# A change to a kernel

A Trainium2 kernel in raw Bass. Each change is traced through the code before it is run; then its result is given, and at the end why.

## The inputs

From the reference program:

~~~python
kernel_name = 'mk_macaron_d1_jaxref_r8_90b18b'
~~~

The reference program's inputs, by name, type and shape:

~~~text
L0_attn_x: float32 [4, 1024, 128]
L0_attn_w_qkv: float32 [384, 128]
L0_attn_w_proj: float32 [128, 128]
L0_attn_b_proj: float32 [128]
L0_attn_rel_bias_table: float32 [32, 16]
L0_ffn_ln1_w: float32 [128]
L0_ffn_ln1_b: float32 [128]
L0_ffn_w_qkv: float32 [128, 384]
L0_ffn_w_proj: float32 [128, 128]
L0_ffn_ln2_w: float32 [128]
L0_ffn_ln2_b: float32 [128]
L0_ffn_gate_w: float32 [128, 8]
L0_ffn_gate_b: float32 [8]
L0_ffn_w1: float32 [8, 128, 512]
L0_ffn_w2: float32 [8, 512, 128]
~~~

## The kernel

This version passes the check below. Parts that the changes do not touch are left out, as marked.

~~~python
from contextlib import ExitStack
import numpy as np
import concourse.bass as bass
from concourse import mybir
F32 = mybir.dt.float32
BF16 = mybir.dt.bfloat16
I32 = mybir.dt.int32
ALU = mybir.AluOpType
ACT = mybir.ActivationFunctionType
AX = mybir.AxisListType
P = 128
B, N, C, H = 4, 1024, 128, 16
# ... lines 13 to 15 left out
KT = N // P
HALF = 512
# ... lines 18 to 20 left out
FAR_STEPS = KT // 2
FAR_ROWS = 3 * FAR_STEPS
# ... lines 23 to 28 left out
E, HID = 8, 4 * C
MT = 2 * KT + E
# ... lines 31 to 34 left out
STRIP_AT = 3 * P
# ... lines 36 to 47 left out
UNIT_STEPS = 2 * KT
# ... lines 49 to 52 left out
STAGES = 3
BLOCKS = STAGES * B
UNITS = BLOCKS * QUADS
STEPS = UNITS * UNIT_STEPS
# ... lines 57 to 96 stand in the diff
SPLIT_SINCE, STORE_SINCE = 5, 9
STATS_AHEAD, NORM_AHEAD = 9, 7
PROJECTS = FIRST + sorted([key for key in OUTPUTS if key not in FIRST], key=lambda key: project_step(*key))
CUTS = 8
QUIET = (0, 1, 2, 6, 7)
STRIP_CUTS = 4
NEAR_STEPS = [8 * w + 5 for w in (WINDOWS - 1, WINDOWS + 2, WINDOWS + 5, WINDOWS + 7)]
# ... lines 104 to 110 stand in the diff
    def sem(self, name):
        self.used += 1
        return self.pool[self.used - 1]
def build(nc, x, out, w, consts):
    with ExitStack() as ctx:
        def sb(name, shape, dt=F32):
            return ctx.enter_context(nc.sbuf_tensor(name, shape, dt))
        def dram(name, shape, dt=F32):
            return nc.dram_tensor(name, shape, dt, kind="Internal").ap()
        k = Core()
        k.w, k.consts, k.sb = w, consts, sb
        k.pool = [ctx.enter_context(nc.semaphore(f"signal{i}")) for i in range(SEMAPHORES)]
        k.used = 0
        k.x = sb("x_tokens", [P, TILES, C])
# ... lines 125 to 131 left out
        k.q_dram = dram("q_parts", [B, PARTS * D, H, N], BF16)
        k.k_dram = dram("k_parts", [B, PARTS * D, H, N], BF16)
        k.max_dram = dram("neg_max", [16, 3, P], BF16)
        k.far_dram = dram("far_rows", [FAR_ROWS, H, N], BF16)
        k.strip_dram = dram("bias_by_rel", [H, RELS], BF16)
        k.window = dram("bias_window", [QUADS, WINDOW, NEAR_SET], BF16)
        k.strips = dram("bias_strips", [H, P, STRIP], BF16)
        k.cuts = dram("bias_cuts", [QUADS, P, NEAR * NEAR_SET], BF16)
# ... lines 140 to 147 stand in the diff
    def put(*what):
        place[what] = len(place)
    for m in range(FIRST_MAX):
        put("max", 0, m)
# ... lines 152 to 158 left out
def taken_places():
# ... lines 160 to 162 left out
    for key in FIRST:
        for what in ("p_turn", "p_q", "p_k", "p_v"):
            put(what, *key)
    for step in range(LAST_STEP):
# ... lines 167 to 170 left out
        for n, b, trip in DOWN_STEPS.get(step, ()):
# ... lines 172 to 175 left out
        for n, b, h in OUTPUTS:
            since = step - output_step(n, b, h)
            if since == 1:
                put("o_project", n, b, h)
            if since in (8, 9) and n != 1:
                put(("o_norm", "o_gate")[since - 8], n, b, h)
# ... lines 182 to 185 left out
        for n, b in SETS:
            if step == route_step(n, b) + 3:
                put("r_count", n, b)
            for trip in range(trips(n, b)):
                since = step - trip_step(n, b, trip)
                if since == 0:
                    put("m_turn", n, b, trip)
                if since == 1:
                    for r in range(SLOTS):
                        put("m_hidden", n, b, trip, r)
    return place
def stages(nc, k, x, out):
    c, w = k.consts, k.w
    staged = [k.sem(f"a_staged{p}") for p in range(STAGED)]
    strips_in = [k.sem(f"a_strips_in{p}") for p in range(2)]
    near_in = [k.sem(f"a_near_in{p}") for p in range(2)]
    near_cut, near_set, near_kept = k.sem("near_cut"), k.sem("near_set"), k.sem("near_kept")
    sheared = [k.sem(f"sheared{quad}") for quad in range(QUADS)]
    strips_cut, ident_ready = k.sem("strips_cut"), k.sem("ident_ready")
    filled, drained, far_added, row_maxed = k.sem("filled"), k.sem("drained"), k.sem("far_added"), k.sem("row_maxed")
    max_turned = k.sem("max_turned")
    max_parts, max_out, max_rows = k.sem("max_parts"), k.sem("max_out"), k.sem("max_rows")
    max_chain, scored, taken, pv = k.sem("max_chain"), k.sem("scored"), k.sem("taken"), k.sem("pv")
    heads_sb, heads_recips, heads_normed = k.sem("heads_sb"), k.sem("heads_recips"), k.sem("heads_normed")
    heads_out, heads_in, sums_in, recips_out = (k.sem(s) for s in ("heads_out", "heads_in", "sums_in", "recips_out"))
    weights_in, chain = k.sem("weights_in"), k.sem("pool_chain")
    first_in, tables_in, x_in, ones_in, bank_ready = (k.sem(s) for s in ("first_in", "tables_in", "x_in", "ones_in", "bank_ready"))
    scaled = k.sem("scaled")
    zeros_ready, steps_ready, window_ready, far_ready = (k.sem(s) for s in ("zeros", "steps", "window", "far"))
    window_mm, bias_mm, bias_sb, bias_chain = (k.sem(s) for s in ("window_mm", "bias_mm", "bias_sb", "bias_chain"))
    zeroed, steps_in, by_rel, stored = k.sem("zeroed"), k.sem("steps_in"), k.sem("by_rel"), k.sem("stored")
    p_bn, p_stats, p_normed, p_split, p_stored = (k.sem(f"p_{s}") for s in ("bn", "stats", "normed", "split", "stored"))
    o_added, o_kept, o_bn, o_stats, o_normed = (k.sem(f"o_{s}") for s in ("added", "kept", "bn", "stats", "normed"))
    last_begun, last_scaled = k.sem("last_begun"), k.sem("last_scaled")
# ... lines 220 to 226 stand in the diff
    probs = k.sb("probs", [P, 3 * 4, HALF])
    heads_t = k.sb("heads_t", [P, HALF])
    values, recips = k.sb("values", [P, HALF]), k.sb("weight_recips", [P, HALF])
# ... lines 230 to 242 left out
    zeros = strips[0][:, :, :].rearrange("p j c -> p (j c)").bitcast(F32)[:, 0:MT // 2 * C]
# ... lines 244 to 257 left out
    w_qkv = {False: k.sb("w_qkv_ffn", [P, 3, C]), True: k.sb("w_qkv_mid", [P, 3, C])}
    w_proj = {False: k.sb("w_proj_ffn", [P, C]), True: k.sb("w_proj_mid", [P, C])}
    aff1, aff2 = k.sb("ln1_affine", [P, 2]), k.sb("ln2_affine", [P, 2])
    b_proj = k.sb("b_proj", [P, C])
    gate_w, gate_b = k.sb("gate_w", [P, E]), k.sb("gate_b", [P, E])
# ... lines 263 to 265 left out
    yn = k.sb("p_yn", [P, 4, C])
# ... lines 267 to 270 left out
    attended = k.sb("o_attended", [P, 4, C])
    z = k.sb("o_z", [P, 4, C])
    z_bn6, z_mv, z_rstd = k.sb("o_bn6", [P, 4, 6]), k.sb("o_mean_var", [P, 4, 2]), k.sb("o_rstd", [P, 4])
    zn = k.sb("o_zn", [P, 2 * KT, C])
    zt = k.sb("o_znt", [P, HALF])
    gates, logits = k.sb("gates", [P, 2 * KT, E]), k.sb("logits", [P, 2 * KT, E])
    best, rank, hot = k.sb("best", [P, MT]), k.sb("rank", [P, 2 * KT, E]), k.sb("hot", [P, 2 * KT, E], BF16)
    counts = k.sb("counts", [P, (2 * KT + 1) * E])
# ... lines 279 to 286 stand in the diff
    y = [k.sb(f"m_y{p}", [P, SLOTS, C]) for p in range(2)]
    y_t = k.sb("m_yt", [P, SLOTS * P])
    w1 = [[k.sb(f"m_w1_{p}_{r}", [P, HID]) for r in range(SLOTS)] for p in range(2)]
    w2 = [[k.sb(f"m_w2_{p}_{r}", [P, 4, C]) for r in range(SLOTS)] for p in range(2)]
    hidden = [k.sb(f"m_hidden{r}", [P, HID]) for r in range(SLOTS)]
    expert_out = k.sb("m_out", [P, SLOTS, C])
    slots = [k.psum_all[:, 0:2, :], k.psum_all[:, 2:4, :]]
    taken_bank, heads_bank = k.psum[4:7], k.psum[7]
    reduced, seat = reduced_places(), taken_places()
    project_index = {key: i for i, key in enumerate(PROJECTS)}
    output_index = {key: i for i, key in enumerate(OUTPUTS)}
    ffn_index = {key: i for i, key in enumerate(key for key in OUTPUTS if key[0] != 1)}
    set_index = {key: i for i, key in enumerate(SETS)}
    scale_index = {key: i for i, key in enumerate(key for key in PROJECTS if key[0] != 1)}
    STORE_DMAS = len(Q_RUNS) + len(K_RUNS)
    WEIGHT_DMAS = 16
    def stage_of(u):
        return u // (B * QUADS)
    def is_mid(u):
        return stage_of(u) == 1
    def batch_of(u):
        return u // QUADS % B
    def trip_index(n, b, trip):
        return TRIP_KEYS.index((n, b, trip))
# ... lines 311 to 329 stand in the diff
        return probs[:, 0:3, :].bitcast(BF16).rearrange("p s (t c) -> p s t c", t=2), probs[:, 4:6, :]
    def group_tiles(b, h):
        return slice(b * KT + h * 4, b * KT + h * 4 + 4)
    def head_rows(s, count):
        return slice(s * HEAD_ROWS, s * HEAD_ROWS + count)
    def loads_before(u):
        return sum(6 if is_mid(v) else 4 for v in range(u % STAGED, u + 1, STAGED))
    stores_issued = [0]
    def load_first(sp):
        tokens = x.rearrange("b (t p) c -> p (b t) c", p=P)
        for dst, src in (
            (k.x[:, 0:4, :], tokens[:, 0:4, :]), (k.ident[:, :], c["ident"]), (aff1[:, :], w["ffn"]["ln1"]),
            (w_qkv[False][:, :, :], w["ffn"]["qkv"]), (k.x[:, 4:8, :], tokens[:, 4:8, :]),
# ... lines 343 to 347 left out
    def load_weights(sp):
        for dst, src in (
# ... lines 350 to 353 left out
            (tri[:, :], c["before"]), (down[:, :], c["down"].partition_broadcast(P)),
# ... lines 355 to 358 left out
    def load_others(sp):
        tokens = x.rearrange("b (t p) c -> p (b t) c", p=P)
        sp.dma_start(k.x[:, KT:, :], tokens[:, KT:, :]).then_inc(x_in, 16)
    def store_bias(sp):
# ... lines 363 to 378 left out
        sp.dma_start(k.strip_dram, bias_high).then_inc(by_rel, 16)
        sp.wait_ge(zeroed, 2 * 16)
        for e in range(FAR_STEPS):
# ... lines 382 to 389 stand in the diff
        if step < STEPS:
            sp.wait_ge(scored, seat["exp", step // UNIT_STEPS, step % UNIT_STEPS * 4] + 1)
    def load_unit(sp, u, piece):
        b, quad, p = batch_of(u), u % QUADS, u % STAGED
# ... lines 394 to 422 left out
    def shear_near(sp, quad, piece):
        run, p = NEAR // 16 * NEAR_SET, piece * 16
        sp.dma_start(k.cuts[quad].rearrange("p (o e) -> o p e", o=16)[:, p:p + 16],
                     bass.AP(k.window.tensor, (quad * WINDOW + WINDOW // 2 - MARGIN - p) * NEAR_SET,
# ... lines 427 to 445 left out
        at = (p + s * P // 2) % P
        sp.dma_start(dst[at:at + 32, s], src[p:p + 32, s]).then_inc(near_kept, 16)
    def store_parts(sp, n, b, h):
# ... lines 449 to 451 left out
        for t, dram, runs in ((0, k.q_dram, Q_RUNS), (1, k.k_dram, K_RUNS)):
            for first, count, source in runs:
                src = part[:, source, t, :]
                if len(src.shape) == 2:
                    src = src.unsqueeze(1).to_broadcast([P, count, HALF])
                sp.dma_start(dram[b, first * D:(first + count) * D, :, h * HALF:(h + 1) * HALF].rearrange(
# ... lines 458 to 466 left out
    def load_heads(sp, n, b, h):
        at, block = output_index[n, b, h], n * B + b
# ... lines 469 to 475 left out
    def store_recips(sp, n, b, h):
        at = output_index[n, b, h]
        sp.wait_ge(heads_recips, at + 1)
        sp.dma_start(k.recips[at % 2].rearrange("h (o c) -> (h o) c", o=P // H), sums[:, :]).then_inc(recips_out, 16)
    def load_recips(sp, n, b, h):
        at = output_index[n, b, h]
# ... lines 482 to 488 stand in the diff
            sp.wait_ge(taken, seat[("m_turn", *trip_key(done - 2))] + 1)
        sp.dma_start(y[done % 2][:, :, :], k.sorted[p].rearrange("(t p) c -> p t c", p=P)[
# ... lines 491 to 497 stand in the diff
            sp.wait_ge(routed, set_index[n, b] + 1)
            if done >= 2:
                sp.wait_ge(taken, seat[("m_hidden", *trip_key(done - 2), SLOTS - 1)] + 1)
        sp.dma_start(w1[done % 2][r][:, :], w["ffn"]["w1"][bass.ds(expert_of(sp, n, b, trip, r), 1), :, :].rearrange(
            "o p h -> p (o h)")).then_inc(w1_in[done % 2], 16)
    def load_w2(sp, n, b, trip, r):
        done = trip_index(n, b, trip)
        if r == 0:
            sp.wait_ge(routed, set_index[n, b] + 1)
            if done >= 2:
                sp.wait_ge(taken, seat[("m_down", *trip_key(done - 2))] + 1)
        sp.dma_start(w2[done % 2][r][:, :, :], w["ffn"]["w2"][bass.ds(expert_of(sp, n, b, trip, r), 1), :, :].rearrange(
# ... lines 510 to 532 stand in the diff
            elif piece < QUADS * (CUTS + STRIP_CUTS):
                shear_strip(sp, piece - QUADS * CUTS)
        for quad in range(QUADS):
            since = step - NEAR_STEPS[quad]
            if -1 - CUT_LOADS <= since < -1:
                cut_near(sp, quad, since + 1 + CUT_LOADS)
            if 7 <= since < 15:
                keep_near(sp, quad, since - 7)
# ... lines 541 to 547 stand in the diff
                store_recips(sp, n, b, h)
            if since == (-2 if last else -3):
                load_recips(sp, n, b, h)
# ... lines 551 to 553 left out
        for n, b in SETS:
            first = trip_step(n, b, 0)
            for i, since in enumerate(WEIGHT_LOADS):
                if step == route_step(n, b) + since:
                    (load_w1, load_w2)[i // SLOTS % 2](sp, n, b, i // (2 * SLOTS), i % SLOTS)
            for trip in range(2):
                if step == first - 3 + trip:
# ... lines 561 to 579 stand in the diff
        instruction.then_inc(chain, 1)
        pool.wait_ge(chain, links[0])
    def pool_near(pool, quad):
# ... lines 583 to 604 left out
    def pool_heads(pool, n, b, h):
        at = output_index[n, b, h]
        pool.wait_ge(heads_in, (at + 1) * 32)
        if at:
            pool.wait_ge(taken, seat[("o_project", *OUTPUTS[at - 1])] + 1)
        pool.tensor_tensor(ht[:, :], values[:, :], recips[:, :], op=ALU.mult).then_inc(heads_normed, 1)
    def to_power(pool, dst, var):
        link(pool, pool.tensor_scalar(moved_var[:, :], var, EPS, None, op0=ALU.add))
        link(pool, pool.tensor_tensor(dst, moved_var[:, :], k.minus_half[:, :], op=ALU.pow))
    def pool_scale(pool, n, b, h):
        at, group = project_index[n, b, h], group_tiles(b, h)
# ... lines 616 to 625 left out
        pool.tensor_tensor(scale, scale, rstd[:, group], op=ALU.mult).then_inc(scaled, 1)
        return scale
    def pool_norm(pool, n, b, h):
        at, first = project_index[n, b, h], group_tiles(b, h).start
# ... lines 630 to 632 left out
        if at:
            pool.wait_ge(taken, seat[("p_turn", *PROJECTS[at - 1])] + 1)
# ... lines 635 to 638 left out
    def pool_split(pool, n, b, h):
        at, (part, _) = project_index[n, b, h], split_tiles(n, b, h)
        pool.wait_ge(taken, seat["p_k", n, b, h] + 1)
        pool.wait_ge(p_stored, at * STORE_DMAS * 16)
        link(pool, pool.tensor_copy(part[:, 0, :, :], qk[:, :, :]))
        link(pool, pool.tensor_tensor(qk[:, :, :], qk[:, :, :], part[:, 0, :, :], op=ALU.subtract))
        link(pool, pool.tensor_copy(part[:, 1, :, :], qk[:, :, :]))
        pool.tensor_tensor(part[:, 2, :, :], qk[:, :, :], part[:, 1, :, :], op=ALU.subtract).then_inc(p_split, 1)
    def pool_add(pool, n, b, h):
        at, group = output_index[n, b, h], group_tiles(b, h)
        first, x = group.start, k.x[:, group, :]
        pool.wait_ge(taken, seat["o_project", n, b, h] + 1)
        if n == 1:
            link(pool, pool.tensor_tensor(x, x, attended[:, :, :], op=ALU.add))
            pool.tensor_tensor(x, x, b_proj[:, :].unsqueeze(1).to_broadcast([P, 4, C]), op=ALU.add).then_inc(o_added, 1)
            pool.wait_ge(o_added, at + 1)
            pool.sem_inc(o_kept, 1)
            return
        if ffn_index[n, b, h]:
            pool.wait_ge(o_normed, ffn_index[n, b, h])
        for t in range(4):
            last = pool.tensor_scalar(z[:, t, :], k.x[:, first + t, :], mv[:, first + t, 0:1],
                                      rstd[:, first + t:first + t + 1], op0=ALU.subtract, op1=ALU.mult)
        link(pool, last)
        pool.tensor_tensor(z[:, :, :], z[:, :, :], attended[:, :, :], op=ALU.add).then_inc(o_added, 1)
        pool.wait_ge(o_added, at + 1)
        link(pool, pool.tensor_scalar(attended[:, :, :], z[:, :, :], 0.5, None, op0=ALU.mult))
        pool.tensor_tensor(x, x, attended[:, :, :], op=ALU.add).then_inc(o_kept, 1)
        pool.wait_ge(o_kept, at + 1)
    def pool_begin_last(pool, n, b, h):
        first = group_tiles(b, h).start
        pool.wait_ge(o_normed, ffn_index[n, b, h])
        for t in range(4):
            last = pool.tensor_scalar(z[:, t, :], k.x[:, first + t, :], mv[:, first + t, 0:1],
                                      rstd[:, first + t:first + t + 1], op0=ALU.subtract, op1=ALU.mult)
        last.then_inc(last_begun, 1)
    def pool_end_last(pool, n, b, h):
        x = k.x[:, group_tiles(b, h), :]
        pool.wait_ge(o_stats, ffn_index[n, b, h] + 1)
        link(pool, pool.tensor_scalar(moved_var[:, :], z_mv[:, :, 1], EPS, None, op0=ALU.add))
        pool.tensor_tensor(z_rstd[:, :], moved_var[:, :], k.minus_half[:, :], op=ALU.pow).then_inc(last_scaled, 1)
        link(pool, pool.tensor_scalar(attended[:, :, :], z[:, :, :], 0.5, None, op0=ALU.mult))
        link(pool, pool.tensor_tensor(x, x, attended[:, :, :], op=ALU.add))
    def pool_norm_output(pool, n, b, h):
# ... lines 683 to 721 stand in the diff
                continue
            if since == 2:
                pool_add(pool, n, b, h)
# ... lines 725 to 727 left out
            if step == project_step(n, b, h) + SPLIT_SINCE:
                pool_split(pool, n, b, h)
        for n, b, h in PROJECTS[2:]:
# ... lines 731 to 744 stand in the diff
                pool_near(pool, quad)
    def max_place(m):
        half, rest_ = divmod(m, MAX_PAIRS // 2)
# ... lines 748 to 753 left out
    def open_bank(pe, *what):
        at = seat[what]
        if at >= 3:
            pe.wait_ge(taken, at - 2)
# ... lines 758 to 760 left out
        at = reduced["max", u, m]
# ... lines 762 to 789 left out
    def pe_near(pe, u, e):
        half, kt = divmod(e // 4, KT)
        if e == 0:
            pe.wait_ge(near_in[u % 2], ((u - B * QUADS) // 2 + 1) * len(NEAR_LOADS) * 16)
            pe.wait_ge(ident_ready, 1)
        for part_ in range(3):
# ... lines 796 to 807 left out
    def pe_pv(pe, step, part_):
# ... lines 809 to 814 left out
        pe.wait_ge(taken, seat["exp", u, 4 * t + 3] + 1)
# ... lines 816 to 854 left out
    def pe_project_qk(pe, n, b, h, s):
        bank = open_bank(pe, ("p_q", "p_k")[s], n, b, h)
        pe.wait_ge(taken, seat["p_turn", n, b, h] + 1)
# ... lines 858 to 864 left out
    def pe_output_project(pe, n, b, h):
        bank = open_bank(pe, "o_project", n, b, h)
        pe.wait_ge(heads_normed, output_index[n, b, h] + 1)
# ... lines 868 to 871 left out
    def pe_norm_turn(pe, n, b, h):
        bank = open_bank(pe, "o_norm", n, b, h)
        pe.wait_ge(o_normed, ffn_index[n, b, h] + 1)
# ... lines 875 to 877 left out
    def pe_gate(pe, n, b, h):
        bank = open_bank(pe, "o_gate", n, b, h)
        pe.wait_ge(taken, seat["o_norm", n, b, h] + 1)
# ... lines 881 to 883 left out
    def pe_count(pe, n, b):
        bank = open_bank(pe, "r_count", n, b)
        pe.wait_ge(hot_ready, set_index[n, b] + 1)
        if set_index[n, b] == 0:
            pe.wait_ge(ident_ready, 3)
        count = set_tiles(n, b)
# ... lines 890 to 897 left out
    def pe_tokens_turn(pe, n, b, trip):
        bank = open_bank(pe, "m_turn", n, b, trip)
        pe.wait_ge(m_in[trip_index(n, b, trip) % 2], (trip_index(n, b, trip) // 2 + 1) * 16)
# ... lines 901 to 903 left out
    def pe_hidden(pe, n, b, trip, r):
        bank, done = open_bank(pe, "m_hidden", n, b, trip, r), trip_index(n, b, trip)
        if r == 0:
            pe.wait_ge(taken, seat["m_turn", n, b, trip] + 1)
            pe.wait_ge(w1_in[done % 2], (done // 2 + 1) * SLOTS * 16)
# ... lines 909 to 912 left out
    def pe_down(pe, n, b, trip):
        bank, done = open_bank(pe, "m_down", n, b, trip), trip_index(n, b, trip)
        pe.wait_ge(w2_in[done % 2], (done // 2 + 1) * SLOTS * 16)
        for r in range(SLOTS):
            pe.wait_ge(taken, seat["m_hidden", n, b, trip, r] + 1)
# ... lines 918 to 922 left out
        for n, b, trip in DOWN_STEPS.get(step, ()):
# ... lines 924 to 952 left out
    def take(act, *what):
        act.wait_ge(scored, seat[what] + 1)
        return taken_bank[seat[what] % 3]
    def act_exp(act, u, e):
        step = u * UNIT_STEPS + e // 4
# ... lines 958 to 960 left out
        act.activation(probs[:, step % 3 * 4 + e % 4, :], bank[:, :], ACT.Exp).then_inc(taken, 1)
# ... lines 962 to 966 left out
    def act_project_turn(act, n, b, h):
        bank = take(act, "p_turn", n, b, h)
        if n == 1:
            act.activation(yt[:, :], bank[:, :], ACT.Copy).then_inc(taken, 1)
        else:
            act.activation(yt[:, :], bank[:, :], ACT.Identity, bias=aff1[:, 1:2], scale=aff1[:, 0:1]).then_inc(taken, 1)
    def act_project_qk(act, n, b, h, s):
# ... lines 974 to 977 left out
        act.activation(qk_[:, s, :], bank[:, :], ACT.Copy, scale=(SCALE, 1.0)[s]).then_inc(taken, 1)
    def act_project_v(act, n, b, h):
        bank = take(act, "p_v", n, b, h)
        act.activation(k.v[:, group_tiles(b, h), :, 0:D], bank[:, :].rearrange("p (t h d) -> p t h d", t=4, d=D),
                       ACT.Copy).then_inc(taken, 1)
    def act_output(act, n, b, h):
        at = output_index[n, b, h]
        bank = take(act, "o_project", n, b, h)
        if at:
            act.wait_ge(o_kept, at)
        act.activation(attended[:, :, :], bank[:, :].rearrange("p (t c) -> p t c", t=4), ACT.Copy).then_inc(taken, 1)
    def act_gate(act, n, b, h, since):
        if since == 8:
            bank = take(act, "o_norm", n, b, h)
# ... lines 992 to 1000 stand in the diff
        for n, b, h in OUTPUTS:
            since = step - output_step(n, b, h)
            if since == 1:
# ... lines 1004 to 1006 left out
        for n, b, h in PROJECTS[2:]:
            since = step - project_step(n, b, h)
            what = PROJECT_SINCE.get(since)
            if what == "p_turn":
                act_project_turn(act, n, b, h)
            if what in ("p_q", "p_k"):
                act_project_qk(act, n, b, h, ("p_q", "p_k").index(what))
            if what == "p_v":
                act_project_v(act, n, b, h)
        for n, b in SETS:
            if step == route_step(n, b) + 3:
                bank = take(act, "r_count", n, b)
                size = (set_tiles(n, b) + 1) * E
                act.activation(counts[:, 0:size], bank[:, 0:size], ACT.Copy).then_inc(taken, 1)
            for trip in range(trips(n, b)):
                since = step - trip_step(n, b, trip)
                if since == 0:
                    bank = take(act, "m_turn", n, b, trip)
                    act.activation(y_t[:, :], bank[:, 0:SLOTS * P], ACT.Identity, bias=aff2[:, 1:2],
                                   scale=aff2[:, 0:1]).then_inc(taken, 1)
                if since == 1:
                    for r in range(SLOTS):
                        bank = take(act, "m_hidden", n, b, trip, r)
                        act.activation(hidden[r][:, :], bank[:, :], ACT.Gelu_apprx_tanh).then_inc(taken, 1)
    def act_middle(act, step):
        for n, b, trip in DOWN_STEPS.get(step, ()):
            bank, done = take(act, "m_down", n, b, trip), trip_index(n, b, trip)
            if done:
                act.wait_ge(m_stored, done * 16)
            act.activation(expert_out[:, :, :], bank[:, 0:SLOTS * C].rearrange("p (r c) -> p r c", r=SLOTS),
                           ACT.Copy, scale=0.5).then_inc(taken, 1)
    def dve_max(dve, u, m):
        half, i, t, chunk = max_place(m)
        at = reduced["max", u, m]
        slot = slots[at % 2]
        qtile = half * 4 + t
        if is_mid(u) and m == 0:
            dve.wait_ge(strips_in[u % 2], ((u - B * QUADS) // 2 + 1) * len(STRIP_LOADS) * 16)
# ... lines 1045 to 1048 left out
        else:
            first = (KT - 1 - qtile) * P + chunk * HALF - STRIP_AT
# ... lines 1051 to 1061 left out
    def dve_far(dve, u):
# ... lines 1063 to 1066 left out
        dve.tensor_tensor(far, far, strips[u % 2][:, :, STRIP - 1:STRIP].to_broadcast([P, 4, 3]),
                          op=ALU.add).then_inc(far_added, 1)
    def dve_row_max(dve, u, half):
        dve.wait_ge(drained, reduced["max", u, (half + 1) * (MAX_PAIRS // 2) - 1] + 1)
        if is_mid(u) and half == 0:
            dve.wait_ge(far_added, u - B * QUADS + 1)
# ... lines 1073 to 1097 left out
        at = output_index[n, b, h]
        dve.wait_ge(sums_in, (at + 1) * 16)
        dve.reciprocal(sums[:, :], sums[:, :]).then_inc(heads_recips, 1)
    def dve_stats(dve, n, b, h):
        at, group = project_index[n, b, h], group_tiles(b, h)
        if n == 1:
            wait_gathered(dve, 0, b)
        if n == 2:
            dve.wait_ge(o_added, output_index[1, b, h] + 1)
# ... lines 1107 to 1120 left out
    def dve_first_norm(dve, n, b, h):
        at, group = project_index[n, b, h], group_tiles(b, h)
        dve.wait_ge(scaled, at + 1)
        if at:
            dve.wait_ge(taken, seat[("p_turn", *PROJECTS[at - 1])] + 1)
# ... lines 1126 to 1129 left out
    def dve_first_split(dve, n, b, h):
        part, qk_ = split_tiles(n, b, h)
        dve.wait_ge(taken, seat["p_k", n, b, h] + 1)
# ... lines 1133 to 1136 left out
    def dve_bias(dve):
# ... lines 1138 to 1164 left out
        dve_link(dve, dve.tensor_tensor(far_sum[:, 1:2], far_sum[:, 0:1], far_parts[:, 0:1], op=ALU.subtract))
        dve_link(dve, dve.tensor_copy(far_parts[:, 1:2], far_sum[:, 1:2]))
        dve_link(dve, dve.tensor_tensor(far_sum[:, 0:1], far_sum[:, 1:2], far_parts[:, 1:2], op=ALU.subtract))
# ... lines 1168 to 1182 stand in the diff
        last.then_inc(o_normed, 1)
    def dve_output_stats(dve, n, b, h):
        at = ffn_index[n, b, h]
        dve.wait_ge(o_added, output_index[n, b, h] + 1)
        if at:
            dve.wait_ge(o_normed, at)
# ... lines 1189 to 1199 left out
    def per_expert(t, count):
        return t.unsqueeze(1).to_broadcast([P, count, E])
    def dve_choose(dve, n, b, i):
        count = set_tiles(n, b)
        best_, rank_, logits_ = best[:, 0:count], rank[:, 0:count, :], logits[:, 0:count, :]
        spread = best_.unsqueeze(2).to_broadcast([P, count, E])
        dve.wait_ge(route_chain, route_links[0])
# ... lines 1207 to 1213 stand in the diff
        if i == 2:
            route_link(dve, dve.tensor_tensor(rank_, logits_, spread, op=ALU.is_equal))
        if i == 3:
            route_link(dve, dve.tensor_tensor(rank_, rank_, per_expert(down[:, :], count), op=ALU.mult))
        if i == 4:
            route_link(dve, dve.reduce_max(best_, rank_, AX.X))
        if i == 5:
# ... lines 1221 to 1227 stand in the diff
        if i == 0:
            dve.wait_ge(taken, seat["r_count", n, b] + 1)
            dve.wait_ge(hot_ready, at + 1)
            route_link(dve, dve.tensor_tensor(over_, total.unsqueeze(2).to_broadcast([P, E, count]),
                                            bounds[:, 0:count].unsqueeze(1).to_broadcast([P, E, count]), op=ALU.is_gt))
        if i == 1:
            route_link(dve, dve.reduce_sum(tiles[:, :], over_, AX.X))
        if i == 2:
            route_link(dve, dve.tensor_tensor(over[:, :, 0:E], per_expert(tiles[:, :], E),
                                            upto[:, :].rearrange("p (a b) -> p a b", b=E), op=ALU.mult))
        if i == 3:
            route_link(dve, dve.reduce_sum(ends[:, :], over[:, :, 0:E], AX.X))
# ... lines 1240 to 1243 left out
        if i == 6:
            route_link(dve, dve.tensor_tensor(rank_, counts[:, 0:count * E].rearrange("p (t e) -> p t e", e=E),
                                            per_expert(starts[:, :], count), op=ALU.add))
        if i == 7:
            route_link(dve, dve.tensor_tensor(rank_, rank_, hot[:, 0:count, :], op=ALU.mult))
# ... lines 1249 to 1257 stand in the diff
                                            per_expert(ends[:, :], made), op=ALU.is_ge))
        if i == 11:
            route_link(dve, dve.reduce_sum(best[:, 0:made], later[:, 0:made, :], AX.X))
        if i == 12:
            route_link(dve, dve.tensor_scalar(best[:, 0:made], best[:, 0:made], float(E - 1), None, op0=ALU.min))
        if i == 13:
            dve.tensor_copy(expert[p][:, 0:made], best[:, 0:made]).then_inc(routed, 1)
    def dve_route(dve, step, i):
        for n, b in SETS:
            since = step - route_step(n, b)
            if since in (0, 1, 2):
                dve_choose(dve, n, b, since * 2 + i)
            if 5 <= since < 9:
                for op in range(((since - 5) * 2 + i) * 2, min(((since - 5) * 2 + i) * 2 + 2, 14)):
# ... lines 1272 to 1284 stand in the diff
                dve_stats(dve, n, b, h)
    with nc.Block() as block:
        @block.sync
        def _(sp):
# ... lines 1289 to 1291 left out
            for key in FIRST:
                store_parts(sp, *key)
# ... lines 1294 to 1300 left out
            for step in range(LAST_STEP):
                u, t = divmod(step, UNIT_STEPS)
                if u < UNITS:
                    if t == 0 and u < UNITS - 1:
                        if u:
                            sp.wait_ge(scored, seat["exp", u - 1, EXP_TILES - 1] + 1)
# ... lines 1307 to 1318 left out
                    if u + 2 < UNITS and u + 2 not in LATE_UNITS and t in UNIT_LOADS:
                        load_unit(sp, u + 2, UNIT_LOADS.index(t))
# ... lines 1321 to 1326 left out
            sp.wait_ge(finished, (B + 1) * 16)
# ... lines 1328 to 1471 left out
~~~

## The check

Each version is built for the chip and then run in the instruction-level simulator with its race detector on. The run must end, and the outputs must be finite and agree with the reference within bounds. A version can fail by a data race, a semaphore race, a deadlock, NaN or inf, wrong values, a read of memory that it has not written, or a refusal by the build. The simulator fills memory that was never written with NaN and refuses most reads of bytes that still belong to an earlier tile.

## Change 1, to the kernel above

~~~diff
--- before.py
+++ after.py
@@ -57,40 +57,49 @@
 WINDOWS = QUADS * UNIT_STEPS // 8
 SLOTS = 3
 OUTPUTS = [(n, b, h) for n in range(STAGES) for b in range(B) for h in range(2)]
-BATCHES = {(0, 0): (0, 1), (0, 2): (2, 3), (2, 0): (0, 1), (2, 2): (2,), (2, 3): (3,)}
-SETS = list(BATCHES)
-SET_OF = {(n, b): (n, first) for (n, first), batches in BATCHES.items() for b in batches}
+BATCHES = {(0, 0): (0, 1), (0, 2): (2, 3), (2, 0): (0, 1), (2, 2): (2,)}
+GROUPS = {key: [(b, h) for b in batches for h in range(2)] for key, batches in BATCHES.items()}
+GROUPS[STAGES - 1, B - 1], GROUPS[STAGES - 1, B] = [(B - 1, 0)], [(B - 1, 1)]
+SETS = list(GROUPS)
+SET_OF = {(key[0], *group): key for key, groups in GROUPS.items() for group in groups}
+TABLES = dict(zip(SETS, (0, 1, 0, 1, 0, 2)))
 def trips(n, b):
-    return -(-(len(BATCHES[n, b]) * KT + E - 1) // SLOTS)
+    return -(-(len(GROUPS[n, b]) * 4 + E - 1) // SLOTS)
 assert all(trips(n, b) * SLOTS <= MT for n, b in SETS)
 TRIP_KEYS = [(n, b, trip) for n, b in SETS for trip in range(trips(n, b))]
 LAST = [(STAGES - 1, B - 1, h) for h in range(2)]
 def output_step(n, b, h):
     if (n, b, h) in LAST:
-        return STEPS - 1 + 7 * h
+        return STEPS - 1 + 20 * h
     return 8 * (WINDOWS * (n * B + b + 1) + h) + 3
 def route_step(n, b):
-    last = BATCHES[n, b][-1]
-    if (n, last, 1) in LAST:
-        return output_step(n, last, 1) + 10
+    last, h = GROUPS[n, b][-1]
+    if (n, last, h) in LAST:
+        return output_step(n, last, h) + 10
     return 8 * (WINDOWS * (n * B + last + 1) + 2) + 5
-FIRST_TRIP = {1: 26, 2: 28}
-SCATTER = {1: (13, 14, 15, 16, 17, 18, 19, 20), 2: tuple(range(10, 26))}
+SCATTER = {1: (10, 11, 12, 13), 2: (13, 14, 15, 16, 17, 18, 19, 20), 4: tuple(range(10, 26))}
+FIRST_TRIP, TRIP_STEPS = {1: 26, 2: 26, 4: 28}, {1: 3, 2: 4, 4: 3}
 GATHER = (0, 0, 1, 1, 2, 2, 3, 3)
+LATE_TRIPS = {(STAGES - 1, B - 2, 2): STEPS + 1, (STAGES - 1, B - 2, 3): STEPS + 13, (STAGES - 1, B - 2, 4): STEPS + 21}
+LATE_LOADS = {(STAGES - 1, B - 2, 2): 8}
 def trip_step(n, b, trip):
-    return route_step(n, b) + FIRST_TRIP[len(BATCHES[n, b])] + (3 if len(BATCHES[n, b]) == 2 else 4) * trip
-def gather_step(n, b):
-    key = SET_OF[n, b]
-    if (n, b, 1) in LAST:
+    if (n, b, trip) in LATE_TRIPS:
+        return LATE_TRIPS[n, b, trip]
+    return route_step(n, b) + FIRST_TRIP[len(GROUPS[n, b])] + TRIP_STEPS[len(GROUPS[n, b])] * trip
+def gather_step(n, b, h):
+    key = SET_OF[n, b, h]
+    if (n, b, h) in LAST:
         return trip_step(*key, trips(*key) - 1) + 8
-    if len(BATCHES[key]) == 1:
+    if len(GROUPS[key]) == 2:
         return route_step(*key) + 8 * (WINDOWS + 3)
     return route_step(*key) + 54 + 32 * BATCHES[key].index(b)
+def heads_ahead(n, b, h):
+    return 12 if (n, b, h) == LAST[1] else 0
 def project_step(n, b, h):
     if n == 0:
         return 8 * ((b - 1) * 2 + h) + 9
     if n == 1:
-        return gather_step(0, b) + 6 * h + 18
+        return gather_step(0, b, h) + 6 * h + 18
     return output_step(1, b, 1) + 8 * h + 72
 FIRST = [(0, 0, 0), (0, 0, 1)]
 PROJECT_SINCE = {0: "p_turn", 2: "p_q", 3: "p_k", 4: "p_v"}
@@ -104,7 +113,7 @@
 CUT_LOADS = 8
 UNIT_LOADS, NEAR_LOADS, STRIP_LOADS = (6, 7, 8, 9, 10, 14), (0, 1, 2, 3, 6, 7, 8, 9), (10, 11, 14, 15)
 WEIGHT_LOADS = (12, 13, 14, 17, 18, 19, 20, 21, 22, 25, 26, 27)
-LAST_STEP = gather_step(2, B - 1) + 8
+LAST_STEP = gather_step(*LAST[1]) + 8
 DOWN_STEPS = {trip_step(*key) + 2: [key] for key in TRIP_KEYS}
 LATE_UNITS = [(B + b) * QUADS for n, b in SETS if n == 0]
 class Core:
@@ -140,8 +149,8 @@
         k.nears = dram("bias_near", [QUADS, P, NEAR_SET * NEAR], BF16)
         k.heads = [[dram(f"heads{p}_{h}", [VC, H, HALF]) for h in range(2)] for p in range(2)]
         k.recips = [dram(f"recips{p}", [H, HALF]) for p in range(2)]
-        k.sorted = [dram(f"sorted_tokens{p}", [MT * P, C]) for p in range(2)]
-        k.moved = [dram(f"expert_out{p}", [MT * P, C]) for p in range(2)]
+        k.sorted = [dram(f"sorted_tokens{p}", [MT * P, C]) for p in range(3)]
+        k.moved = [dram(f"expert_out{p}", [MT * P, C]) for p in range(3)]
         stages(nc, k, x, out)
 def reduced_places():
     place = {}
@@ -220,7 +229,7 @@
     last_gathered = [k.sem(f"last_gathered{i}") for i in range(2)]
     hot_ready, routed = k.sem("hot_ready"), k.sem("routed")
     route_chain = k.sem("route_chain")
-    scattered = [k.sem(f"scattered{p}") for p in range(2)]
+    scattered = [k.sem(f"scattered{p}") for p in range(3)]
     gathered = [[k.sem(f"gathered{p}_{i}") for i in range(2)] for p in range(2)]
     m_in, m_stored, finished = [k.sem(f"m_in{p}") for p in range(2)], k.sem("m_stored"), k.sem("finished")
     w1_in, w2_in = [k.sem(f"w1_in{p}") for p in range(2)], [k.sem(f"w2_in{p}") for p in range(2)]
@@ -279,8 +288,8 @@
     over, tiles = k.sb("over", [P, E, 2 * KT]), k.sb("expert_tiles", [P, E])
     ends, starts = k.sb("tile_ends", [P, E]), k.sb("tile_starts", [P, E])
     later = k.sb("later", [P, MT, E])
-    rows = [k.sb(f"rows{p}", [P, 2 * KT], I32) for p in range(2)]
-    expert = [k.sb(f"tile_expert{p}", [P, MT], I32) for p in range(2)]
+    rows = [k.sb(f"rows{p}", [P, 2 * KT], I32) for p in range(3)]
+    expert = [k.sb(f"tile_expert{p}", [P, MT], I32) for p in range(3)]
     tri, tri_b, ones = k.sb("before", [P, P]), k.sb("before_b", [P, P], BF16), k.sb("ones", [P, P], BF16)
     down, bounds = k.sb("down", [P, E]), k.sb("tile_bounds", [P, 2 * KT])
     numbers, upto = k.sb("tile_numbers", [P, MT]), k.sb("upto", [P, E * E])
@@ -311,19 +320,27 @@
     def trip_key(done):
         return TRIP_KEYS[done]
     def set_tiles(n, b):
-        return len(BATCHES[n, b]) * KT
+        return len(GROUPS[n, b]) * 4
+    def with_table(at):
+        return [i for i in range(at + 1) if TABLES[SETS[i]] == TABLES[SETS[at]]]
     def moved_tiles(at):
-        return sum(set_tiles(*SETS[i]) for i in range(at % 2, at + 1, 2))
+        return sum(set_tiles(*SETS[i]) for i in with_table(at))
     def wait_gathered(engine, n, b):
-        at, i = set_index[SET_OF[n, b]], BATCHES[SET_OF[n, b]].index(b)
-        sets = [s for s in range(at % 2, at + 1, 2) if len(BATCHES[SETS[s]]) > i]
-        engine.wait_ge(gathered[at % 2][i], len(sets) * KT * 16)
+        key = SET_OF[n, b, 0]
+        i = BATCHES[key].index(b)
+        sets = [s for s in with_table(set_index[key]) if len(GROUPS[SETS[s]]) > 2 * i]
+        engine.wait_ge(gathered[TABLES[key]][i], len(sets) * KT * 16)
+    def group_tiles_of(n, b, h):
+        first = GROUPS[SET_OF[n, b, h]].index((b, h)) * 4
+        return range(first, first + 4)
     def zn_tiles(n, b, h):
-        first = BATCHES[SET_OF[n, b]].index(b) * KT + h * 4
+        first = 4 if (n, b, h) == LAST[1] else group_tiles_of(n, b, h).start
         return range(first, first + 4)
-    def zn_before(n, b):
-        at, i = set_index[SET_OF[n, b]], BATCHES[SET_OF[n, b]].index(b)
-        return (SETS[at - 1][0], BATCHES[SETS[at - 1]][i]) if at else None
+    def zn_before(n, b, h):
+        if not set_index[SET_OF[n, b, h]]:
+            return None
+        before = SETS[3 if (n, b, h) in LAST else set_index[SET_OF[n, b, h]] - 1]
+        return (before[0], *GROUPS[before][zn_tiles(n, b, h).start // 4])
     def split_tiles(n, b, h):
         if project_index[n, b, h] != 1:
             return all_parts, qk
@@ -382,8 +399,8 @@
             dst = k.far_dram.rearrange("(s e) h n -> e h s n", e=FAR_STEPS)[e]
             sp.dma_start(dst[:, :, e * 2 * P:(e + 1) * 2 * P], far).then_inc(stored, 16)
     def store_zeros(sp):
-        for p in range(2):
-            for part_ in range(2):
+        for p in range(3):
+            for part_ in range(2 if p < 2 else 1):
                 sp.dma_start(k.sorted[p].rearrange("(o t p) c -> o p t c", o=2, p=P)[part_],
                              zeros.rearrange("p (t c) -> p t c", c=C)).then_inc(stored, 16)
     def pace(sp, step):
@@ -482,7 +499,7 @@
         sp.wait_ge(recips_out, (at + 1) * 16)
         sp.dma_start(recips[:, :], bass.AP(k.recips[at % 2].tensor, 0, [[0, D], [HALF, H], [1, HALF]])).then_inc(heads_in, 16)
     def load_tokens(sp, n, b, trip):
-        at, p, done = set_index[n, b], set_index[n, b] % 2, trip_index(n, b, trip)
+        at, p, done = set_index[n, b], TABLES[n, b], trip_index(n, b, trip)
         if trip == 0:
             sp.wait_ge(scattered[p], moved_tiles(at) * 16)
         if done >= 2:
@@ -491,7 +508,7 @@
             :, trip * SLOTS:(trip + 1) * SLOTS, :]).then_inc(m_in[done % 2], 16)
     def expert_of(sp, n, b, trip, r):
         at = trip * SLOTS + r
-        return sp.value_load(expert[set_index[n, b] % 2][0:1, at:at + 1], min_val=0, max_val=E - 1)
+        return sp.value_load(expert[TABLES[n, b]][0:1, at:at + 1], min_val=0, max_val=E - 1)
     def load_w1(sp, n, b, trip, r):
         done = trip_index(n, b, trip)
         if r == 0:
@@ -510,23 +527,21 @@
             "o (q p) c -> p (o q) c", p=P)).then_inc(w2_in[done % 2], 16)
     def store_tokens(sp, n, b, trip):
         sp.wait_ge(taken, seat["m_down", n, b, trip] + 1)
-        sp.dma_start(k.moved[set_index[n, b] % 2].rearrange("(t p) c -> p t c", p=P)[
+        sp.dma_start(k.moved[TABLES[n, b]].rearrange("(t p) c -> p t c", p=P)[
             :, trip * SLOTS:(trip + 1) * SLOTS, :], expert_out[:, :, :]).then_inc(m_stored, 16)
     def store_batch(sp, b):
-        tokens = out[b].rearrange("(t p) c -> p t c", p=P)
-        if (2, b, 1) in LAST:
-            for h in range(2):
-                sp.wait_ge(last_gathered[h], 4 * 16)
-                sp.dma_start(tokens[:, h * 4:h * 4 + 4, :], k.x[:, group_tiles(b, h), :]).then_inc(finished, 16)
-            return
         wait_gathered(sp, 2, b)
-        sp.dma_start(tokens, k.x[:, b * KT:(b + 1) * KT, :]).then_inc(finished, 16)
+        sp.dma_start(out[b].rearrange("(t p) c -> p t c", p=P), k.x[:, b * KT:(b + 1) * KT, :]).then_inc(finished, 16)
+    def store_last(sp, n, b, h):
+        sp.wait_ge(last_gathered[h], 4 * 16)
+        sp.dma_start(out[b].rearrange("(t p) c -> p t c", p=P)[:, h * 4:h * 4 + 4, :], k.x[:, group_tiles(b, h), :]
+                     ).then_inc(finished, 16)
     def sp_between(sp, step):
         if step % 8 in QUIET:
             piece = step // 8 * len(QUIET) + QUIET.index(step % 8)
             if piece == 0:
                 sp.wait_ge(by_rel, (CHUNKS + 1) * 16)
-                sp.wait_ge(stored, (4 + FAR_STEPS) * 16)
+                sp.wait_ge(stored, (5 + FAR_STEPS) * 16)
                 sp.wait_ge(steps_in, STAGED * 4 * 16)
             if piece < QUADS * CUTS:
                 shear_near(sp, *divmod(piece, CUTS))
@@ -541,7 +556,7 @@
         if step % KT == 2 and KT < step <= STEPS + 2:
             store_heads(sp, step // KT - 1)
         for n, b, h in OUTPUTS:
-            last, since = (n, b, h) in LAST, step - output_step(n, b, h)
+            last, since = (n, b, h) in LAST, step - output_step(n, b, h) + heads_ahead(n, b, h)
             if since == (-4 if last else -8):
                 load_heads(sp, n, b, h)
             if since == (-3 if last else -4):
@@ -561,19 +576,23 @@
                     load_tokens(sp, n, b, trip)
             count = trips(n, b)
             for trip in range(count):
-                if step == trip_step(n, b, trip) + 1 and trip + 2 < count:
+                since = step - trip_step(n, b, trip) - LATE_LOADS.get((n, b, trip), 0)
+                if since == 1 and trip + 2 < count:
                     load_tokens(sp, n, b, trip + 2)
-                if step == trip_step(n, b, trip) + 2 and trip + 2 < count:
+                if since == 2 and trip + 2 < count:
                     for r in range(SLOTS):
                         load_w1(sp, n, b, trip + 2, r)
-                if step == trip_step(n, b, trip) + 3:
+                if since == 3:
                     store_tokens(sp, n, b, trip)
                     if trip + 2 < count:
                         for r in range(SLOTS):
                             load_w2(sp, n, b, trip + 2, r)
-        for b in range(B):
-            if step == gather_step(2, b) + 4:
+        for b in range(B - 1):
+            if step == (gather_step(2, b, 0) + 4 if b < B - 2 else gather_step(*LAST[1]) - 4):
                 store_batch(sp, b)
+        for h in range(2):
+            if step == gather_step(*LAST[1]) - 2 + 6 * h:
+                store_last(sp, *LAST[h])
     links = [0]
     def link(pool, instruction):
         links[0] += 1
@@ -683,39 +702,39 @@
         at = ffn_index[n, b, h]
         pool.wait_ge(o_stats, at + 1)
         to_power(pool, z_rstd[:, :], z_mv[:, :, 1])
-        before = zn_before(n, b)
+        before = zn_before(n, b, h)
         if before:
             at = set_index[SET_OF[before]]
-            pool.wait_ge(scattered[at % 2], moved_tiles(at) * 16)
-            pool.wait_ge(taken, seat[("o_norm", *before, h)] + 1)
+            pool.wait_ge(scattered[TABLES[SETS[at]]], moved_tiles(at) * 16)
+            pool.wait_ge(taken, seat[("o_norm", *before)] + 1)
         for t, tile in enumerate(zn_tiles(n, b, h)):
             last = pool.tensor_scalar(zn[:, tile, :], z[:, t, :], z_mv[:, t, 0:1], z_rstd[:, t:t + 1],
                                       op0=ALU.subtract, op1=ALU.mult)
         last.then_inc(o_normed, 1)
     def pool_scatter(pool, n, b, t):
-        p = set_index[n, b] % 2
+        p = TABLES[n, b]
         if t == 0:
-            pool.wait_ge(o_normed, ffn_index[n, BATCHES[n, b][-1], 1] + 1)
+            pool.wait_ge(o_normed, ffn_index[n, *GROUPS[n, b][-1]] + 1)
             pool.wait_ge(routed, set_index[n, b] + 1)
         pool.indirect_dma_start(
             out=k.sorted[p], out_offset=bass.IndirectOffsetOnAxis(ap=rows[p][:, t:t + 1], axis=0),
-            in_=zn[:, t, :], in_offset=None).then_inc(scattered[p], 16)
+            in_=zn[:, zn_tiles(n, *GROUPS[n, b][0]).start + t, :], in_offset=None).then_inc(scattered[p], 16)
     def pool_gather(pool, n, b, t):
-        key = SET_OF[n, b]
-        at, i = set_index[key], BATCHES[key].index(b)
-        if t == 0:
+        key, h = SET_OF[n, b, t // 4], t // 4
+        p, at = TABLES[key], group_tiles_of(n, b, h).start + t % 4
+        if t % 4 == 0:
             pool.wait_ge(m_stored, (trip_index(*key, trips(*key) - 1) + 1) * 16)
         pool.indirect_dma_start(
-            out=k.x[:, b * KT + t, :], out_offset=None, in_=k.moved[at % 2],
-            in_offset=bass.IndirectOffsetOnAxis(ap=rows[at % 2][:, i * KT + t:i * KT + t + 1], axis=0),
-            compute_op=ALU.add).then_inc(last_gathered[t // 4] if (n, b, 1) in LAST else gathered[at % 2][i], 16)
+            out=k.x[:, b * KT + t, :], out_offset=None, in_=k.moved[p],
+            in_offset=bass.IndirectOffsetOnAxis(ap=rows[p][:, at:at + 1], axis=0), compute_op=ALU.add
+        ).then_inc(last_gathered[h] if (n, b, h) in LAST else gathered[p][BATCHES[key].index(b)], 16)
     def pool_between(pool, step):
         for n, b, h in OUTPUTS:
             since = step - output_step(n, b, h)
-            if since == -1:
+            if since == -1 - heads_ahead(n, b, h):
                 pool_heads(pool, n, b, h)
-            if (n, b, h) == LAST[1]:
-                if since == -1:
+            if (n, b, h) in LAST:
+                if since == (-2, -10)[h]:
                     pool_begin_last(pool, n, b, h)
                 if since == 4:
                     pool_end_last(pool, n, b, h)
@@ -731,14 +750,14 @@
             if step == project_step(n, b, h) - NORM_AHEAD:
                 pool_norm(pool, n, b, h)
         for n, b in SETS:
-            for t, since in enumerate(SCATTER[len(BATCHES[n, b])]):
+            for t, since in enumerate(SCATTER[len(GROUPS[n, b])]):
                 if step == route_step(n, b) + since:
                     if step < STEPS:
                         pool.wait_ge(scored, seat["exp", step // UNIT_STEPS, step % UNIT_STEPS * 4] + 1)
                     pool_scatter(pool, n, b, t)
-        for n, b in SET_OF:
+        for n, b in [(n, b) for n, b, h in SET_OF if h == 0]:
             for t, since in enumerate(GATHER):
-                if step == gather_step(n, b) + (0 if len(BATCHES[SET_OF[n, b]]) == 1 else since):
+                if step == gather_step(n, b, t // 4) + (0 if len(GROUPS[SET_OF[n, b, 0]]) <= 2 else since):
                     pool_gather(pool, n, b, t)
         for quad in range(QUADS):
             if step == NEAR_STEPS[quad]:
@@ -992,9 +1011,9 @@
             act.activation(zt[:, :], bank[:, :], ACT.Identity, bias=aff2[:, 1:2], scale=aff2[:, 0:1]).then_inc(taken, 1)
         else:
             bank = take(act, "o_gate", n, b, h)
-            first = zn_tiles(n, b, h).start
-            if set_index[SET_OF[n, b]]:
-                act.wait_ge(hot_ready, set_index[SET_OF[n, b]])
+            first = group_tiles_of(n, b, h).start
+            if set_index[SET_OF[n, b, h]]:
+                act.wait_ge(hot_ready, set_index[SET_OF[n, b, h]])
             act.activation(gates[:, first:first + 4, :], bank[:, 0:4 * E].rearrange("p (t e) -> p t e", e=E),
                            ACT.Copy).then_inc(taken, 1)
     def act_between(act, step):
@@ -1168,15 +1187,15 @@
         dve_link(dve, dve.tensor_copy(far_parts[:, 2:3], far_sum[:, 0:1]))
         dve.tensor_copy(far, far_parts.unsqueeze(2).to_broadcast([H, 3, 2 * P])).then_inc(far_ready, 1)
     def dve_add_last(dve, n, b, h):
-        dve.wait_ge(last_begun, 1)
+        dve.wait_ge(last_begun, h + 1)
         dve.wait_ge(taken, seat["o_project", n, b, h] + 1)
         dve.tensor_tensor(z[:, :, :], z[:, :, :], attended[:, :, :], op=ALU.add).then_inc(o_added, 1)
     def dve_norm_last(dve, n, b, h):
-        before = zn_before(n, b)
+        before = zn_before(n, b, h)
         at = set_index[SET_OF[before]]
-        dve.wait_ge(last_scaled, 1)
-        dve.wait_ge(scattered[at % 2], moved_tiles(at) * 16)
-        dve.wait_ge(taken, seat[("o_norm", *before, h)] + 1)
+        dve.wait_ge(last_scaled, h + 1)
+        dve.wait_ge(scattered[TABLES[SETS[at]]], moved_tiles(at) * 16)
+        dve.wait_ge(taken, seat[("o_norm", *before)] + 1)
         for t, tile in enumerate(zn_tiles(n, b, h)):
             last = dve.tensor_scalar(zn[:, tile, :], z[:, t, :], z_mv[:, t, 0:1], z_rstd[:, t:t + 1],
                                      op0=ALU.subtract, op1=ALU.mult)
@@ -1207,7 +1226,7 @@
         if i == 0:
             if set_index[n, b]:
                 dve.wait_ge(routed, set_index[n, b])
-            dve.wait_ge(taken, seat["o_gate", n, BATCHES[n, b][-1], 1] + 1)
+            dve.wait_ge(taken, seat["o_gate", n, *GROUPS[n, b][-1]] + 1)
             route_link(dve, dve.tensor_tensor(logits_, gates[:, 0:count, :], per_expert(gate_b[:, :], count), op=ALU.add))
         if i == 1:
             route_link(dve, dve.reduce_max(best_, logits_, AX.X))
@@ -1221,7 +1240,7 @@
             dve.tensor_tensor(hot[:, 0:count, :], rank_, spread, op=ALU.is_equal).then_inc(hot_ready, 1)
     def dve_place(dve, n, b, i):
         at = set_index[n, b]
-        p, count, made = at % 2, set_tiles(n, b), trips(n, b) * SLOTS
+        p, count, made = TABLES[n, b], set_tiles(n, b), trips(n, b) * SLOTS
         total, over_ = counts[:, count * E:(count + 1) * E], over[:, :, 0:count]
         best_, rank_ = best[:, 0:count], rank[:, 0:count, :]
         dve.wait_ge(route_chain, route_links[0])
@@ -1249,9 +1268,9 @@
         if i == 8:
             route_link(dve, dve.reduce_sum(best_, rank_, AX.X))
         if i == 9:
-            if at >= 2:
-                for batch in BATCHES[SETS[at - 2]]:
-                    wait_gathered(dve, SETS[at - 2][0], batch)
+            for before in with_table(at)[-2:-1]:
+                for batch in BATCHES[SETS[before]]:
+                    wait_gathered(dve, SETS[before][0], batch)
             route_link(dve, dve.tensor_copy(rows[p][:, 0:count], best_))
         if i == 10:
             route_link(dve, dve.tensor_tensor(later[:, 0:made, :], numbers[:, 0:made].unsqueeze(2).to_broadcast([P, made, E]),
@@ -1272,13 +1291,13 @@
                     dve_place(dve, n, b, op)
     def dve_between(dve, step):
         for n, b, h in OUTPUTS:
-            if step == output_step(n, b, h) - (3 if (n, b, h) in LAST else 5):
+            if step == output_step(n, b, h) - (3 + heads_ahead(n, b, h) if (n, b, h) in LAST else 5):
                 dve_heads(dve, n, b, h)
-            if step == output_step(n, b, h) + 2 and (n, b, h) == LAST[1]:
+            if step == output_step(n, b, h) + 2 and (n, b, h) in LAST:
                 dve_add_last(dve, n, b, h)
             if step == output_step(n, b, h) + 4 and n != 1:
                 dve_output_stats(dve, n, b, h)
-            if step == output_step(n, b, h) + 5 and (n, b, h) == LAST[1]:
+            if step == output_step(n, b, h) + 5 and (n, b, h) in LAST:
                 dve_norm_last(dve, n, b, h)
         for n, b, h in PROJECTS[2:]:
             if step == project_step(n, b, h) - STATS_AHEAD:
~~~

### Trace

1. Hunks in order.
 - Constants: batch 3 of stage 2 splits into sets (2,3)=[(3,0)] and (2,4)=[(3,1)]. `TABLES` gives (0,1,0,1,0,2). `output_step` of the last half moves from +7 to +20. `SCATTER`, `FIRST_TRIP`, `LATE_TRIPS`, `LATE_LOADS` and `gather_step` gain entries.
 - `LAST_STEP`; third `k.sorted`/`k.moved` in DRAM; third `scattered` semaphore; third `rows` and `expert` in SBUF.
 - Helpers: `with_table`, `moved_tiles`, `wait_gathered`, `group_tiles_of`, `zn_tiles`, `zn_before`.
 - `store_zeros` issues 5 DMAs and the `stored` wait becomes (5 + FAR_STEPS)*16.
 - SP: token, weight and expert loads indexed by table; `store_last`; `heads_ahead`; shifted loads.
 - Pool: norm, scatter, gather; both `LAST` keys now take `pool_begin_last`/`pool_end_last`.
 - ACT: gates go by group index.
 - DVE: last add and last norm for both halves; `rows` guard; heads timing.

2. Numbers. With QUADS = 4 (16 heads, 4 per unit, an inference as the line is left out), STEPS = 768. `output_step` is 707 and 715 for (2,2,0/1), 767 for (2,3,0), 787 for (2,3,1). Route steps: (2,2) 725, (2,3) 777, (2,4) 797. Trips: (2,2) 751, 755, 769, 781, 789; (2,3) 803, 806, 809, 812; (2,4) 823, 826, 829, 832. Gathers: 813, 820, 840. LAST_STEP = 848.

3. Is `sorted[2]` filled where it is read? "(o t p) c", o=2, part 0 covers tiles 0..11. `trips` for one group is ceil(11/3) = 4, so 12 tiles are loaded. 512 tokens over 8 experts need at most 4+7 = 11 tiles. `sp.wait_ge(stored, (5 + FAR_STEPS) * 16)` matches 2+2+1 stores plus 4. Closed.

4. Does `with_table(at)[-2:-1]` guard `rows`? at=2 gives [0], at=3 gives [1], at=4 gives [2], at=5 gives an empty list on its own fresh table. `BATCHES[SETS[before]]` exists in each case. `wait_gathered` for (2,2): sets 1 and 3, so 2*8*16. Both halves of batch 3 use `last_gathered[h]`, 4*16 each. The counts agree.

5. `zn` reuse. (2,3,0) writes tiles 0..3, and its predecessor is SETS[3] group 0, (2,2,0). (2,3,1) writes tiles 4..7, predecessor (2,2,1). `dve.wait_ge(scattered[TABLES[SETS[at]]], moved_tiles(at) * 16)` covers the (2,2) scatters. `pool_scatter` for (2,4) starts at `zn_tiles(...).start` = 4. Those lines close it.

6. Loads in the late trips. (2,2) trip 2 is index 26, at 769; its store and trip-4 loads fall at 778..780, before m_down of trip 3 at 783, which waits `m_stored` for 27 stores. Indices 0..26 are stored by then. Load_w1 of index 33 at step 809 waits m_hidden of index 31, nominally step 810. Could that be a cycle? The ACT work for it needs w1 of 31 (issued at 805), tokens (804), and m_down 30, which waits for the store of 29 (806). None is issued after 809, so no cycle arises there.

7. `last_begun` and `last_scaled` values: begin for h=0 at 765 gives 1, for h=1 at 777 gives 2; DVE waits h + 1. `z` before the second begin: `pool.wait_ge(o_normed, ffn_index)` with 15 needs `dve_norm_last` of (2,3,0), which ends `last.then_inc(o_normed, 1)`. Its inputs are `last_scaled` 1 and earlier counts. Closed.

8. What leaves with `pool_add` for (2,3,0)? Before, only LAST[1] took the begin/end path; (2,3,0) ran `pool_add`, whose last lines are `pool.tensor_tensor(x, x, attended...).then_inc(o_kept, 1)` and `pool.wait_ge(o_kept, at + 1)`. Now `if (n, b, h) in LAST:` ends in `continue`, so (2,3,0) never reaches `pool_add`.
 - `o_added` is still incremented, by `dve_add_last`, so `dve_output_stats` gets 23 and then 24.
 - `o_kept` is incremented in `pool_add` alone among the printed lines. `pool_begin_last` increments only `last_begun`; `pool_end_last` increments `last_scaled`, and its two final operations go through `link`, which increments `chain`.

9. Who waits on `o_kept`? `act_output`: `if at: act.wait_ge(o_kept, at)`. For (2,3,1), `output_index` is 2*8 + 3*2 + 1 = 23, so ACT waits for 23. Outputs 0..21 each add one: the first n=0 output gives 1, a middle one (1,0,0) at index 16 gives 17 by `pool.sem_inc(o_kept, 1)`, and the final (2,2,1), index 21, gives 22. Index 22 gives nothing. The value stays 22.
 Could an unseen line supply the missing unit? Before the change `pool_add` had `pool.wait_ge(o_kept, at + 1)` directly after its own increment, and outputs 0..22 gave exactly the 23 the last output needed; another source would break that exact protocol. `pool_end_last` is printed whole and the diff leaves it alone.

10. Consequence. ACT stops before the o_project evacuation of step 788. `taken` stops, so `dve_add_last` for h=1 waits on its `seat` for ever, and PE stops in `open_bank` once three banks are outstanding. SP stops at a `store_tokens` of (2,2) trip 4. The wait is on a count no queued instruction can raise, so it fails on every schedule. For (2,3,0) itself, at=22 is satisfied, so the stall is met only at the final half.

11. Remaining places. `k.sem` takes one more entry from `k.pool`; SEMAPHORES is left out and cannot be judged. The SBUF growth is 64 + 96 bytes. `ffn_index[n, *GROUPS[n, b][-1]]` is a starred subscript that needs a recent Python; no printed line speaks against one. Gates for (2,3,1) go to tiles 0..3 after `hot_ready` 5, set by the `is_equal` of set (2,3), which follows its reads of gates.

12. Weighing. Tables, zero fill, gathers and trip order hold in the printed lines. The dropped `o_kept` increment is certain: 22 against a wait for 23. The forecast is a hang in the tail, with ACT stuck at `act.wait_ge(o_kept, 23)`.

Verdict before the run: it deadlocks (chance of passing: 4 in 100).

### Result

The version deadlocked.

~~~text
DeadlockException: Deadlock detected!
simulate(): machine quiescent with 15 timeline(s) still parked — deadlock:
  Core 0: ACT is stuck at I-17216 (Activation, kernel.py:1007): signal61 (Sem161) is 22 and must be >= 23. Everything found on this core that adds to it has run; PL I-9091 (TensorTensor, kernel.py:685) is the last in program order.
  Core 0: PE is stuck at
~~~

## Trying a fix

Steps 8 and 9 found this fault. The message has `signal61` at 22 with ACT needing 23: `act_output` of (2,3,1) waits for `o_kept`, which (2,3,0) no longer raises. The message is cut at PE. `pool_end_last` must raise it once its add has read `attended`.

~~~diff
--- before.py
+++ after.py
@@ -698,5 +698,6 @@
         pool.tensor_tensor(z_rstd[:, :], moved_var[:, :], k.minus_half[:, :], op=ALU.pow).then_inc(last_scaled, 1)
         link(pool, pool.tensor_scalar(attended[:, :, :], z[:, :, :], 0.5, None, op0=ALU.mult))
-        link(pool, pool.tensor_tensor(x, x, attended[:, :, :], op=ALU.add))
+        pool.tensor_tensor(x, x, attended[:, :, :], op=ALU.add).then_inc(o_kept, 1)
+        pool.wait_ge(o_kept, output_index[n, b, h] + 1)
     def pool_norm_output(pool, n, b, h):
         at = ffn_index[n, b, h]
~~~

The add of (2,3,0) raises `o_kept` from 22 to 23 after its last read of `attended`, so ACT may overwrite that tile; (2,3,1) then makes 24. The wait for `output_index` + 1 replaces the one in `link`, so Pool still issues its gathers after the add has completed. No space or semaphore is added. The risk left is a fault in the tail that the deadlock hid, such as an unordered reuse in lines left out; the printed waits there look closed. Chance of passing: 86 in 100.

The patched version passed the check.

The run confirms that the count now reaches 23 and that nothing behind the deadlock fails the check; the patched version was not run on a chip. The patch cures the fault. Pool waited for the same add through `link` before, so no overlap and no part of the change is given up. The increment for (2,3,1) serves only Pool's own wait, and no other printed place needs mending.

## Why change 1 failed

A wait for at least a count never passes when the increments that the program holds add up to less than the count. That rule comes from the code, and the message confirms it. Before the change the branch was `(n, b, h) == LAST[1]`, so (2,3,0) still went through `pool_add`, whose increment protected the tile. On a chip ACT would wait for ever too; the Trainium skill's page on debugging hangs names an unsatisfiable semaphore wait as a cause of hangs.

The trace in hindsight. The forecast was right. Steps 8 and 9 decided it, and the patched version bears them out.

Step 9 is false in its middle example, "(1,0,0) at index 16 gives 17": (1,0,0) is index 8 and gives 9; index 16 is (2,0,0). The totals of 22 and 23 are unaffected.

Step 2 rested on QUADS = 4, whose line is left out. Step 11 left the semaphore pool and the starred subscript open; the result settles both, since the version was built and simulated. The message is cut after "PE is stuck at", so it confirms no stall point for PE or SP. Step 10's place for PE does not follow from the printed lines: behind the o_project of step 788 come the m_turn of step 789 and the first m_hidden of step 790, whose `open_bank` passes, and `pe_hidden` then waits with `pe.wait_ge(taken, seat["m_turn", n, b, trip] + 1)`, which already cannot be met.

No second fault was named, and the patched version showed none.

To carry over. When a change sends one more loop item down a special-case path, list every semaphore the ordinary path increments and recount the waits on it, above all cumulative waits made by the next item on another engine.
